# A change to a kernel

A Trainium2 kernel in raw Bass. Each change is traced through the code before it is run; then its result is given, and at the end why.

## The inputs

From the reference program:

~~~python
kernel_name = 'mk_gnn_resnorm_d1_gnn_r8_98109c'
_drawn_inputs = setup_inputs
def setup_inputs(seed: int=0):
    np.random.seed(seed)
    _w = jnp.asarray
    def _rec_inputs():
        import jax
        import jax.numpy as jnp
        _gk = jax.random.key(seed)
        x = -8.776e-05 + 1 * jax.random.normal(jax.random.fold_in(_gk, 1), (12500, 128), jnp.float32)
        src = jax.random.randint(jax.random.fold_in(_gk, 2), (400000,), 0, 12500, jnp.int32)
        dst = jnp.minimum((12500 * jax.random.uniform(jax.random.fold_in(_gk, 3), (400000,)) ** 2.0).astype(jnp.int32), 99999)
        _o = jnp.argsort(dst, stable=True)
        src = src[_o]
        dst = dst[_o]
        edge_weight = jax.random.uniform(jax.random.fold_in(_gk, 12), (400000,), jnp.float32, 0.0, 12)
        return (x, src, dst, edge_weight)
    x, src, dst, edge_weight = _rec_inputs()
    def _L0_gnn_setup():
        import jax, jax.numpy as jnp
        import numpy as np
        import math
        N_ATOMS = 5000
        HIDDEN = 128
        NUM_RBF = 50
        CUTOFF = 10.0
        N_EDGES = 80000
        key = jax.random.key(seed)
        ks = jax.random.split(key, 12)
        s = lambda fan_in: 1.0 / np.sqrt(fan_in)
        inp = {'h': jax.random.normal(ks[0], (N_ATOMS, HIDDEN), dtype=jnp.float32), 'edge_index': jax.random.randint(ks[1], (2, N_EDGES), 0, N_ATOMS, dtype=jnp.int64), 'distances': jax.random.uniform(ks[2], (N_EDGES,), dtype=jnp.float32) * 12.0, 'fw1': jax.random.uniform(ks[3], (NUM_RBF, HIDDEN), jnp.float32, -s(NUM_RBF), s(NUM_RBF)), 'fb1': jnp.zeros((HIDDEN,), jnp.float32), 'fw2': jax.random.uniform(ks[4], (HIDDEN, HIDDEN), jnp.float32, -s(HIDDEN), s(HIDDEN)), 'fb2': jnp.zeros((HIDDEN,), jnp.float32), 'pw': jax.random.uniform(ks[5], (HIDDEN, HIDDEN), jnp.float32, -s(HIDDEN), s(HIDDEN)), 'pb': jnp.zeros((HIDDEN,), jnp.float32), 'mw1': jax.random.uniform(ks[6], (HIDDEN, HIDDEN), jnp.float32, -s(HIDDEN), s(HIDDEN)), 'mb1': jnp.zeros((HIDDEN,), jnp.float32), 'mw2': jax.random.uniform(ks[7], (HIDDEN, HIDDEN), jnp.float32, -s(HIDDEN), s(HIDDEN)), 'mb2': jnp.zeros((HIDDEN,), jnp.float32)}
        return inp
    _L0_gnn_all = _L0_gnn_setup()
    _L0_gnn_in = {k: v for k, v in _L0_gnn_all.items() if k in ('fw1', 'fb1', 'fw2', 'fb2', 'pw', 'pb', 'mw1', 'mb1', 'mw2', 'mb2')}
    del _L0_gnn_all
    return {'x': x, 'src': src, 'dst': dst, 'edge_weight': edge_weight, 'L0_gnn_fw1': _L0_gnn_in['fw1'], 'L0_gnn_fb1': _L0_gnn_in['fb1'], 'L0_gnn_fw2': _L0_gnn_in['fw2'], 'L0_gnn_fb2': _L0_gnn_in['fb2'], 'L0_gnn_pw': _L0_gnn_in['pw'], 'L0_gnn_pb': _L0_gnn_in['pb'], 'L0_gnn_mw1': _L0_gnn_in['mw1'], 'L0_gnn_mb1': _L0_gnn_in['mb1'], 'L0_gnn_mw2': _L0_gnn_in['mw2'], 'L0_gnn_mb2': _L0_gnn_in['mb2']}
def setup_inputs(seed=0):
    import zlib
    import numpy as np
    out = dict(_drawn_inputs(seed))
    spreads = {'L0_gnn_fb1': (0.0, 0.8),
     'L0_gnn_fb2': (0.0, 0.346),
     'L0_gnn_pb': (0.0, 0.432),
     'L0_gnn_mb1': (0.0, 0.512),
     'L0_gnn_mb2': (0.0, 0.1)}
    factors = {'edge_weight': 4.688, 'L0_gnn_fw1': 8.0, 'L0_gnn_fw2': 7.36, 'L0_gnn_pw': 3.245}
    for name, (base, spread) in spreads.items():
        noise = np.random.default_rng([zlib.crc32(name.encode()), seed]).standard_normal(out[name].shape)
        drawn = base * np.exp(spread * noise) if base else spread * noise
        out[name] = jnp.asarray(drawn.astype(out[name].dtype))
    for name, factor in factors.items():
        out[name] = (out[name] * factor).astype(out[name].dtype)
    return out
~~~

## The kernel

This version passes the check below. Parts that the changes do not touch are left out, as marked.

~~~python
import math
from contextlib import ExitStack
import concourse.bass as bass
from concourse import mybir
F32, I32, I16, BF16 = mybir.dt.float32, mybir.dt.int32, mybir.dt.int16, mybir.dt.bfloat16
ALU, ACT, AX = mybir.AluOpType, mybir.ActivationFunctionType, mybir.AxisListType
NODES, HIDDEN, EDGES = 12500, 128, 400000
RBF, CUTOFF, EPS = 50, 10.0, 1e-5
WIDTH = CUTOFF / RBF * 0.5
P = 128
ROW_COLS = (509, 660, 660, 660, 636)
ROW_FIRST = [P * sum(ROW_COLS[:g]) for g in range(len(ROW_COLS))]
MAX_COLS = max(ROW_COLS)
ROW_GROUPS = len(ROW_COLS)
STEPS = [cols.bit_length() for cols in ROW_COLS]
KEPT = (144, 192, 192, 192, 192)
MAX_KEPT = max(KEPT)
THIRDS = 3
ID_BITS = NODES.bit_length()
ID_MASK = (1 << ID_BITS) - 1
TABLE_ROWS = NODES
FAR = 2 * CUTOFF
NO_NODE = 65536.0
MACRO = 4
UNIT = 4 * MACRO
WINDOW = 64
AGG_COLS = 12800
WIDE = 512
ALL_WINDOWS = AGG_COLS // WIDE
TILES = 560
MACROS = TILES // MACRO
GROUP_STARTS = (0, 88, 200, 316, 436, TILES)
GROUPS = len(GROUP_STARTS) - 1
GROUP_SIZES = [GROUP_STARTS[k + 1] - GROUP_STARTS[k] for k in range(GROUPS)]
UNITS = -(-TILES // UNIT)
TABLE_TILES = TILES + 4
TABLE_SLOTS = TABLE_TILES * P
FIRST_EMPTIED = P
REST_EMPTIED = TABLE_TILES - FIRST_EMPTIED
SLOT_MACROS = 8
GATHERED_TILES = max(SLOT_MACROS * MACRO, 2 * UNIT)
EARLY = 2
CAUGHT_UP, AHEAD = 24, 4
def ahead(m):
    return SLOT_MACROS if m < CAUGHT_UP else AHEAD
def group_of(m):
    k = max(g for g in range(GROUPS) if GROUP_STARTS[g] <= MACRO * m)
    return k, MACRO * m - GROUP_STARTS[k]
SHARED = ((160, 4), (304, 2), (TILES, 1))
def sharing(m):
    return next(tiles for end, tiles in SHARED if MACRO * m < end)
ADDED_BY = [0]
for _m in range(MACROS):
    ADDED_BY.append(ADDED_BY[-1] + MACRO // sharing(_m))
ALL_TILES = EDGES // P
GENERAL_TILES = 125
ALL_GROUPS = ALL_TILES // GENERAL_TILES
ALL_UNITS = P // UNIT
CHUNK = 4
SLICE_NODES = P * CHUNK
SLICES = -(-NODES // SLICE_NODES)
CHUNK_ROWS = 125
CHUNK_NODES = CHUNK_ROWS * CHUNK
WHOLE_CHUNKS = NODES // CHUNK_NODES - 1
CHUNKS = WHOLE_CHUNKS + 2
HALF_NODES = CHUNK_NODES // 2
NODE_AFTER = (30, 41, 50, 57, 64, 70, 75, 80, 85, 90, 94, 98, 102, 106, 109, 113,
              116, 120, 123, 126, 129, 132, 135, 137, 139, 140)
ENDING = WHOLE_CHUNKS - 2
ROOTS = ((0, 4), (4, 8), (8, 12), (12, 16), (16, 20), (20, 22), (22, 24), (24, 26))
BATCH_OF = [next(b for b, (lo, hi) in enumerate(ROOTS) if lo <= i < hi) for i in range(CHUNKS)]
RING = 8
FB2, MB2, PB = range(3)
N_BIAS = 3
CLEARED, CLEARED_BY_DVE = 5, 3
ROOT_MAGIC = 1595932665.0
ROOT_STEPS = ((0.703952253 * 2.38924456, -0.703952253), (1.5, -0.5))
COS = [(-1) ** k / math.factorial(2 * k) for k in range(9)]
N_DROP, N_SHIFT0, N_PAIR = 0, 3, 3 + max(STEPS)
N_COUNT, N_ADDRESS, N_CHECK, N_LOAD = 3, 5, 7, 15
N_SELECT, N_ANGLE, N_COSINE, N_ROWS, N_TABLES = 17, 18, 19, 20, 22
MASKS_IN_SBUF = N_ADDRESS - N_SHIFT0
def start_of(k):
    return GROUP_STARTS[k - 1] // MACRO - 3
def slice_rows(i):
    return min(SLICE_NODES, NODES - i * SLICE_NODES) // CHUNK
def is_half(i):
    return i % CHUNKS >= WHOLE_CHUNKS
def per_row(i):
    return CHUNK // 2 if is_half(i) else CHUNK
def first_node(i):
    return i % CHUNKS * CHUNK_NODES - (HALF_NODES if i % CHUNKS == CHUNKS - 1 else 0)
# ... lines 93 to 107 left out
def build(nc, x, src, dst, edge_weight, fw1, fb1, fw2, fb2, pw, pb, mw1, mb1, mw2, mb2, out):
    ctx = ExitStack()
    with ctx:
        def sb(name, shape, dtype=F32):
            return ctx.enter_context(nc.sbuf_tensor(name, shape, dtype))
        def sem(name):
            return ctx.enter_context(nc.semaphore(name))
        proj = nc.dram_tensor("proj_rows", (TABLE_ROWS, HIDDEN), F32).ap()
# ... lines 116 to 185 left out
        before = sb("before", [P, ROW_GROUPS + 1])
# ... lines 187 to 217 left out
        gathered = sb("gathered", [P, GATHERED_TILES, P])
# ... lines 219 to 235 left out
            return ctx.enter_context(nc.psum_tensor(name, [P, 512], F32))
        ps_h = [bank("ps_h0"), bank("ps_h1")]
        ps_w = [bank("ps_w0"), bank("ps_w1")]
        ps_sum = bank("ps_sum")
        ps_prepare = ctx.enter_context(nc.psum_tensor("ps_prepare", [P, 1024], F32))
        ps_rows = ps_prepare[:, 0:512]
        moves_now = ps_prepare.bitcast(I32)[:, CHUNK:CHUNK + MAX_COLS]
        ps_node = bank("ps_node")
        ps_early_t, ps_early = ps_node, ps_sum
        def node_bank(i):
            return ps_rows if i % CHUNKS == WHOLE_CHUNKS else ps_node
        weights_loaded = sem("weights_loaded")
        biases_loaded = sem("biases_loaded")
        pb_loaded = sem("pb_loaded")
        biases_split = sem("biases_split")
        bias_placed = sem("bias_placed")
        biases_ready = sem("biases_ready")
        pw_loaded = sem("pw_loaded")
        const_built = sem("const_built")
        pool_step = sem("pool_step")
        dve_step = sem("dve_step")
        lanes_ready = sem("lanes_ready")
        banks_marked = sem("banks_marked")
        sums_cleared = sem("sums_cleared")
        dist_cleared = sem("dist_cleared")
        x_loaded = [sem(f"x_loaded{i}") for i in range(RING)]
        x_turned = sem("x_turned")
        x_t_ready = sem("x_t_ready")
        projected = sem("projected")
        proj_copied = sem("proj_copied")
        proj_stored = [sem(f"proj_stored{i}") for i in range(RING)]
        proj_table = sem("proj_table")
        edge_dist_loaded = sem("edge_dist_loaded")
        edge_ids_loaded = sem("edge_ids_loaded")
        edges_used = sem("edges_used")
        compacted = sem("compacted")
        rows_stored = sem("rows_stored")
        first_emptied = sem("first_emptied")
        rest_emptied = sem("rest_emptied")
        row_counted = sem("row_counted")
        starts_summed = sem("starts_summed")
        addressed = sem("addressed")
        first_pieces_loaded = sem("first_pieces_loaded")
        first_dist_stored = sem("first_dist_stored")
        pieces_loaded = sem("pieces_loaded")
        selected = sem("selected")
        dist_stored = sem("dist_stored")
        early_turned = sem("early_turned")
        early_t_ready = sem("early_t_ready")
        early_projected = sem("early_projected")
        early_ready = sem("early_ready")
        class Pass:
            def __init__(self, name, slots):
                self.src_ready = sem(name + "_src_ready")
                self.src_turned = sem(name + "_src_turned")
                self.src_taken = sem(name + "_src_taken")
                self.rows_ready = sem(name + "_rows_ready")
                self.turned = sem(name + "_turned")
                self.tables_ready = sem(name + "_tables_ready")
                self.dist_loaded = [sem(f"{name}_dist_loaded{i}") for i in range(2)]
                self.squared = sem(name + "_squared")
                self.rbf_ready = sem(name + "_rbf_ready")
                self.h_ready = sem(name + "_h_ready")
                self.act_ready = sem(name + "_act_ready")
                self.w_ready = sem(name + "_w_ready")
                self.gathered = [sem(f"{name}_gathered{i}") for i in range(slots)]
                self.msg_ready = sem(name + "_msg_ready")
                self.summed = sem(name + "_summed")
                self.added = sem(name + "_added")
        main = Pass("main", SLOT_MACROS)
        general = Pass("general", MACRO)
        beyond_flagged = sem("beyond_flagged")
        beyond_counted = sem("beyond_counted")
        outside_ready = sem("outside_ready")
        main_over = sem("main_over")
        general_slots_free = sem("general_slots_free")
        general_step = sem("general_step")
        general_rows_loaded = sem("general_rows_loaded")
        general_dist_stored = sem("general_dist_stored")
        wide_members = sem("wide_members")
        wide_moved = sem("wide_moved")
        agg_done = sem("agg_done")
        node_step = sem("node_step")
        node_h = sem("node_h")
        node_act_ready = sem("node_act_ready")
        node_out = sem("node_out")
        node_summed = sem("node_summed")
        node_scaled = sem("node_scaled")
        node_normed = sem("node_normed")
        halves_normed = sem("halves_normed")
        x_again = [sem(f"x_again{i}") for i in range(RING)]
        out_stored = [sem(f"out_stored{i}") for i in range(RING)]
        paused = sem("paused")
        def sums_part(i):
# ... lines 330 to 340 left out
        def _(sp):
# ... lines 342 to 379 left out
            for i in range(SLICES):
                sp.wait_ge(proj_copied, i + 1)
                for lo, hi in in_parts(slice_rows(i)):
                    sp.dma_start(slice_of(proj, i)[lo:hi, :], ring_of(i, lo, hi)).then_inc(proj_stored[i % RING], 16)
# ... lines 384 to 394 left out
            def prepare(m):
                for k in range(1, GROUPS):
# ... lines 397 to 399 left out
                    elif n == N_LOAD:
                        load_pieces(k)
                    elif n == N_SELECT:
# ... lines 403 to 463 left out
        def _(pool):
# ... lines 465 to 496 left out
            step(nc.gpsimd.memset(one_lanes[0:3, :], 1.0))
            for i, after in enumerate(NODE_AFTER):
                last = nc.gpsimd.memset(chunk_tile[:, first_node(i) // HALF_NODES:(first_node(i) + CHUNK_ROWS * per_row(i)) // HALF_NODES],
                                        float(P * MACRO * after))
            step(last)
            pool.sem_inc(const_built, 1)
            for table, values in ((fw2_sb, fw2), (mw1_sb, mw1), (mw2_sb, mw2)):
                nc.gpsimd.dma_start(table[:, :], values).then_inc(weights_loaded, 16)
            nc.gpsimd.dma_start(mb1_col[:, :], mb1.rearrange("(n a) -> n a", a=1)).then_inc(weights_loaded, 16)
            for half in range(2):
                nc.gpsimd.dma_start(fw1_halves[64 * half:64 * half + RBF, half, :], fw1).then_inc(weights_loaded, 16)
                nc.gpsimd.dma_start(fw1_halves[64 * half + RBF:64 * half + RBF + 1, half, :],
                                    fb1.rearrange("(a n) -> a n", a=1)).then_inc(weights_loaded, 16)
            def scatter_rows(g):
                pool.wait_ge(addressed, g + 1)
                pool.wait_ge(compacted, g + 1)
                nc.gpsimd.indirect_dma_start(
                    out=slot_tables, out_offset=bass.IndirectOffsetOnAxis(ap=address_i[:, 0:1], axis=0),
                    in_=pairs[:, 0:KEPT[g], :].rearrange("p s c -> p (s c)"), in_offset=None).then_inc(rows_stored, 16)
            def gather_tile(table, c, slot, done, rows=proj):
                nc.gpsimd.indirect_dma_start(
                    out=gathered[:, slot, :], out_offset=None, in_=rows,
                    in_offset=bass.IndirectOffsetOnAxis(ap=table[:, c:c + 1], axis=0)).then_inc(done, 16)
            pool.wait_ge(first_emptied, 16 * THIRDS)
            scatter_rows(0)
            pool.wait_ge(rows_stored, 16)
            nc.gpsimd.dma_start(thirds[:, :, :, :].rearrange("p t s c -> p t (s c)"), thirds_from(0))\
              .then_inc(first_pieces_loaded, 16)
            for i in range(CLEARED_BY_DVE, CLEARED):
                nc.gpsimd.memset(sums_part(i), 0.0).then_inc(sums_cleared, 1)
            pool.wait_ge(selected, 1)
            nc.gpsimd.dma_start(tile_dist[0:GROUP_SIZES[0], :], row_dist[0:GROUP_SIZES[0], :])\
              .then_inc(first_dist_stored, 16)
            def prepare(m):
                for k in range(1, GROUPS):
                    n = m - start_of(k)
                    if n == N_PAIR + 5:
                        if k == 1:
                            pool.wait_ge(rest_emptied, 16 * THIRDS)
                        scatter_rows(k)
            for m in range(MACROS):
                prepare(m)
                k, c = group_of(m)
                if c == 0:
                    pool.wait_ge(main.src_taken, k + 1)
                if m == EARLY:
# ... lines 543 to 548 stand in the diff
            pool.wait_ge(outside_ready, 1)
            outside = pool.value_load(outside_i[0:1, 0:1], min_val=0, max_val=2 * P)
            with pool.If(outside > 0):
                pool.wait_ge(main_over, 1)
                with pool.Fori(0, ALL_GROUPS) as k:
                    pool.wait_ge(general.tables_ready, k + 2)
                    for q in range(ALL_UNITS):
                        wait_apart(pool, general_slots_free, k * ALL_UNITS + (q + 1))
                        for j in range(MACRO):
                            for t in range(MACRO):
                                gather_tile(src_tab[0], UNIT * q + MACRO * j + t, MACRO * j + t,
                                            general.gathered[j])
        @block.scalar
        def _(act):
            for p in (main, general):
                act.sem_inc(p.squared, 1)
            def take_turned(i):
                act.wait_ge(x_turned, i + 1)
                if i >= 2:
                    act.wait_ge(projected, i - 1)
                n = CHUNK * slice_rows(i)
                nc.scalar.activation(x_t[:, i % 2, 0:n], ps_h[i % 2][:, 0:n], ACT.Copy)\
                  .then_inc(x_t_ready, 1)
            def put_bias(i):
                rows = slice_rows(i)
                nc.scalar.activation(ps_w[i % 2][0:rows, :].rearrange("p (j f) -> p j f", j=CHUNK),
                                     pb_bc[0:rows, :, :].to_broadcast([rows, CHUNK, P]), ACT.Copy)
            def zeros(n):
                return ones_cols[:, 0:WIDE].rearrange("p (a n) -> p a n", a=1).to_broadcast([P, n // WIDE, WIDE])
            act.wait_ge(const_built, 1)
            nc.scalar.activation(dist_bc[:, :, :, :].rearrange("p u m (a n) -> p (u m a) n", n=2 * P)
                                 .rearrange("p (b a) n -> p b (a n)", a=2), zeros(2 * MACRO * 2 * P), ACT.Copy,
                                 scale=0.0).then_inc(dist_cleared, 1)
            act.wait_ge(pb_loaded, 16)
            act.wait_ge(banks_marked, 1)
            for i in range(2):
                put_bias(i)
            take_turned(0)
            for i in range(SLICES):
                if i + 1 < SLICES:
                    take_turned(i + 1)
                act.wait_ge(projected, i + 1)
                rows = slice_rows(i)
                nc.scalar.activation(x_ring[0:rows, i % RING, :], ps_w[i % 2][0:rows, :], ACT.Copy)\
                  .then_inc(proj_copied, 1)
                if i + 2 < SLICES:
                    act.wait_ge(proj_copied, i + 1)
                    put_bias(i + 2)
            act.wait_ge(const_built, 4)
            act.wait_ge(biases_split, 1)
            for part in range(3):
                nc.scalar.dma_start(bias_lanes[part:part + 1, :, :], bias_parts[0:1, part, :, :])\
                  .then_inc(bias_placed, 16)
            def radial(p, unit, parity, loads, macros=MACRO):
                n = 2 * P * macros
                act.wait_ge(p.dist_loaded[parity], loads)
                nc.scalar.activation(square[:, 0:n], dist_bc[:, parity, 0:macros, :].rearrange("p m s -> p (m s)"),
                                     ACT.Square, bias=rbf_shift[:, 0:1], scale=rbf_scale[:, 0:1]).then_inc(p.squared, 1)
                act.wait_ge(p.squared, unit + 2)
                nc.scalar.activation(rbf[:, parity, 0:macros, :].rearrange("p m s -> p (m s)"), square[:, 0:n], ACT.Exp,
                                     scale=-1.0 / (2.0 * WIDTH * WIDTH)).then_inc(p.rbf_ready, 1)
            def silu(p, macro, parity):
                act.wait_ge(p.h_ready, macro + 1)
                nc.scalar.activation(act_t[:, parity, :], ps_h[parity][:, :], ACT.Silu).then_inc(p.act_ready, 1)
            def node_silu(i):
                act.wait_ge(node_h, i + 1)
                if i >= 1:
                    act.wait_ge(node_out, i)
                per, n = per_row(i), CHUNK_ROWS * per_row(i)
                nc.scalar.activation(node_act[:, 0:n].rearrange("f (j p) -> f j p", j=per),
                                     node_bank(i)[:, 0:n].rearrange("f (p j) -> f j p", j=per),
                                     ACT.Silu, bias=mb1_col[:, 0:1]).then_inc(node_act_ready, 1)
            def normalise(i):
                act.wait_ge(node_scaled, BATCH_OF[i] + 1 if i < CHUNKS else len(ROOTS) + i - CHUNKS + 1)
                for t in range(per_row(i)):
                    row = chunk_rows(i)[:, t * P:(t + 1) * P]
                    last = nc.scalar.activation(row, row, ACT.Identity, scale=rstd[0:CHUNK_ROWS, i % RING, t:t + 1],
                                                bias=shift[0:CHUNK_ROWS, i % RING, t:t + 1])
                last.then_inc(node_normed, 1)
            def nodes(m):
                for i, after in enumerate(NODE_AFTER):
                    at, place = rooted(i)
                    if i < ENDING - 1 and m == min(at + 3 + place, MACROS - 2):
                        normalise(i)
                    if i <= ENDING and m == after + 3:
                        node_silu(i)
            def early_turned_rows(m):
                act.wait_ge(early_turned, m + 1)
                nc.scalar.activation(x_t[:, m % 2, :], ps_early_t[:, :], ACT.Copy).then_inc(early_t_ready, 1)
            def early_rows(m):
                act.wait_ge(early_projected, m + 1)
                nc.scalar.activation(gathered[:, MACRO * m:MACRO * (m + 1), :].rearrange("p t f -> p (t f)"),
                                     ps_early[:, :], ACT.Copy).then_inc(early_ready, 1)
            for m in range(EARLY):
                early_turned_rows(m)
            act.wait_ge(lanes_ready, 1)
            radial(main, 0, 0, 32)
            early_rows(0)
            for m in range(MACROS):
                unit = m // MACRO + 1
                if unit < UNITS and m % MACRO == 2:
                    radial(main, unit, unit % 2, 32 * (unit // 2 + 1), min(MACRO, MACROS - MACRO * unit))
                silu(main, m, m % 2)
                if m + 1 < EARLY:
                    early_rows(m + 1)
                nodes(m)
            for m in range(MACROS, MACROS + 4):
                nodes(m)
            node_silu(ENDING + 1)
            normalise(ENDING - 1)
            node_silu(WHOLE_CHUNKS)
            normalise(ENDING)
            node_silu(WHOLE_CHUNKS + 1)
            normalise(ENDING + 1)
            act.wait_ge(halves_normed, normed(CHUNKS - 1))
            for lo, hi in out_parts(CHUNKS - 1):
                nc.scalar.dma_start(chunk_of(out, CHUNKS - 1)[lo:hi, :], chunk_rows(CHUNKS - 1, lo, hi))\
                  .then_inc(out_stored[(CHUNKS - 1) % RING], 16)
            act.wait_ge(outside_ready, 1)
            outside = act.value_load(outside_i[0:1, 0:1], min_val=0, max_val=2 * P)
            with act.If(outside > 0):
                with act.Fori(0, ALL_GROUPS * ALL_UNITS) as u:
                    radial(general, u, 0, 32 * (u + 1))
                    for j in range(MACRO):
                        silu(general, u * MACRO + j, j % 2)
                for i in range(CHUNKS, 2 * CHUNKS):
                    node_silu(i)
                    if not is_half(i):
                        normalise(i)
        @block.tensor
        def _(pe):
            pe.wait_ge(const_built, 2)
            for b in ps_w:
                for half in range(2):
                    last = nc.tensor.matmul(b[:, 2 * P * half:2 * P * (half + 1)], ident_halves[:, 0:P],
                                            ident_halves[:, 0:2 * P], start=(half == 0), stop=True,
                                            skip_group_check=True)
            last.then_inc(banks_marked, 1)
            def turn(i):
                pe.wait_ge(x_loaded[i % RING], 16 * slice_transfers(i))
                if i >= 2:
                    pe.wait_ge(x_t_ready, i - 1)
                rows = slice_rows(i)
                for t in range(CHUNK):
                    last = nc.tensor.transpose(ps_h[i % 2][:, t * rows:(t + 1) * rows],
                                               x_ring[0:rows, i % RING, t * P:(t + 1) * P], ident[0:rows, 0:rows])
                last.then_inc(x_turned, 1)
            def project(i):
                rows = slice_rows(i)
                pe.wait_ge(x_t_ready, i + 1)
                for t in range(CHUNK):
# ... lines 700 to 703 left out
            def sum_starts(g):
                pe.wait_ge(row_counted, g + 1)
                pe.wait_ge(main.tables_ready, g)
                nc.tensor.matmul(ps_rows[:, 0:1], all_ones[:, :], before[:, g:g + 1], start=True, stop=False)
                nc.tensor.matmul(ps_rows[:, 0:1], earlier[:, :], counts[:, g:g + 1], start=False, stop=True)
                nc.tensor.matmul(ps_rows[:, 1:2], all_ones[:, :], before[:, g + 1:g + 2], start=True, stop=True)\
# ... lines 710 to 726 left out
            def turn_rows(p, k, tiles):
                pe.wait_ge(p.rows_ready, k + 1)
                if p is main:
# ... lines 730 to 734 left out
                if p is main:
# ... lines 736 to 752 left out
            def sum_tiles(m):
                pe.wait_ge(main.msg_ready, m + 1)
                pe.wait_ge(main.added, ADDED_BY[m] + 1)
                if m == 0:
                    pe.wait_ge(early_ready, EARLY)
# ... lines 758 to 762 left out
                                            start=(t % n == 0), stop=(t % n == n - 1))
                last.then_inc(main.summed, 1)
            def node_first(i):
                if i % CHUNKS == WHOLE_CHUNKS:
                    pe.wait_ge(outside_ready, 1)
                elif i % CHUNKS == WHOLE_CHUNKS + 1:
                    pe.wait_ge(node_summed, i - 1)
                else:
                    pe.wait_ge(node_summed, i)
                first, n = first_node(i), CHUNK_ROWS * per_row(i)
                nc.tensor.matmul(node_bank(i)[:, 0:n], mw1_sb[:, :], agg[:, first:first + n],
                                 start=True, stop=True).then_inc(node_h, 1)
            def node_second(i):
                pe.wait_ge(node_act_ready, i + 1)
                rows, per = CHUNK_ROWS, per_row(i)
                nc.tensor.matmul(node_bank(i)[0:rows, 0:P * per], one_lanes[:, 0:rows], bias_rhs[:, MB2, 0:per, :],
                                 start=True, stop=False, skip_group_check=True)
                for t in range(per):
                    last = nc.tensor.matmul(node_bank(i)[0:rows, t * P:(t + 1) * P],
                                            node_act[:, t * rows:(t + 1) * rows], mw2_sb[:, :],
                                            start=False, stop=True, skip_group_check=True)
                last.then_inc(node_out, 1)
            def nodes(m):
                for i, after in enumerate(NODE_AFTER[:ENDING + 1]):
                    if m == after + 3:
                        node_second(i)
                    if m == after + 2:
                        pe.wait_ge(main.added, ADDED_BY[after] + 1)
                        node_first(i)
                if m == NODE_AFTER[ENDING + 1] + 1:
                    pe.wait_ge(main.added, ADDED_BY[NODE_AFTER[ENDING + 1]] + 1)
                    node_first(ENDING + 1)
                if m == MACROS - 1:
                    node_second(ENDING + 1)
            turn(0)
            turn(1)
            pe.wait_ge(pw_loaded, 16)
            for i in range(SLICES):
                project(i)
                if i + 2 < SLICES:
                    turn(i + 2)
                if i == 1:
                    pe.wait_ge(const_built, 3)
                    sum_starts(0)
                if i == SLICES - 5:
                    turn_src(main, 0, GROUP_SIZES[0])
            def early_turn(m):
                pe.wait_ge(main.gathered[m], 16 * MACRO)
                if m >= 1:
                    pe.wait_ge(early_t_ready, m)
                for t in range(MACRO):
                    last = nc.tensor.transpose(ps_early_t[:, t * P:(t + 1) * P], gathered[:, MACRO * m + t, :],
                                               ident[:, :])
                last.then_inc(early_turned, 1)
            turn_rows(main, 0, GROUP_SIZES[0])
            for m in range(EARLY):
                early_turn(m)
            pe.wait_ge(weights_loaded, 16 * 8)
            pe.wait_ge(biases_ready, 1)
            def prepare(m):
                for k in range(1, GROUPS):
                    n = m - start_of(k)
                    if n == N_COUNT + 1:
                        sum_starts(k)
                    elif n == N_ANGLE + 1:
                        turn_src(main, k, GROUP_SIZES[k])
                    elif n == N_ROWS + 1:
                        turn_rows(main, k, GROUP_SIZES[k])
            for m in range(start_of(1), 0):
                prepare(m)
            def early_project(m):
                pe.wait_ge(early_t_ready, m + 1)
                if m >= 1:
                    pe.wait_ge(early_ready, m)
                nc.tensor.matmul(ps_early[:, :], one_lanes[:, 0:P], bias_rhs[:, PB, :, :], start=True, stop=False,
                                 skip_group_check=True)
                for t in range(MACRO):
                    last = nc.tensor.matmul(ps_early[:, t * P:(t + 1) * P], x_t[:, m % 2, t * P:(t + 1) * P],
                                            pw_sb[:, :], start=False, stop=True, skip_group_check=True)
                last.then_inc(early_projected, 1)
            early_project(0)
            for m in range(2):
                first_layer(main, m, 0, 1)
            for m in range(MACROS):
                second_layer(main, m, m)
                if m + 1 < EARLY:
                    early_project(m + 1)
                if m >= 1:
                    sum_tiles(m - 1)
                if m + 2 < MACROS:
                    first_layer(main, m + 2, (m + 2) // MACRO % 2, (m + 2) // MACRO + 1)
                prepare(m)
                nodes(m)
                if m == FLAGGED_AT + 2:
                    pe.wait_ge(beyond_flagged, 1)
                    nc.tensor.matmul(ps_rows[:, 0:1], all_ones[:, :], bad[:, :], start=True, stop=True)\
                      .then_inc(beyond_counted, 1)
            sum_tiles(MACROS - 1)
            pe.wait_ge(main.added, ADDED_BY[NODE_AFTER[WHOLE_CHUNKS]] + 1)
            node_first(WHOLE_CHUNKS)
            node_second(WHOLE_CHUNKS)
            pe.wait_ge(main.added, ADDED_BY[MACROS] + 1)
            node_first(WHOLE_CHUNKS + 1)
            node_second(WHOLE_CHUNKS + 1)
            pe.wait_ge(outside_ready, 1)
            outside = pe.value_load(outside_i[0:1, 0:1], min_val=0, max_val=2 * P)
            with pe.If(outside > 0):
                with pe.Fori(0, ALL_GROUPS) as k:
                    turn_src(general, k, P)
                    turn_rows(general, k, P)
                    for q in range(ALL_UNITS):
                        for j in range(MACRO):
                            macro = k * (P // MACRO) + (MACRO * q + j)
                            first_layer(general, j, 0, k * ALL_UNITS + (q + 1))
                            second_layer(general, macro, j)
                            wait_apart(pe, general.msg_ready, macro + 1)
                            with pe.Fori(0, ALL_WINDOWS) as w:
                                pe.wait_ge(wide_members, macro * ALL_WINDOWS + w + 1)
                                for t in range(MACRO):
                                    last = nc.tensor.matmul(
                                        ps_sum[:, 0:WIDE], message[:, j % 2, t * P:(t + 1) * P],
                                        gathered[:, UNIT + MACRO * t:UNIT + MACRO * (t + 1), :],
                                        start=(t == 0), stop=(t == MACRO - 1))
                                last.then_inc(general.summed, 1)
                pe.wait_ge(agg_done, 1)
                for i in range(CHUNKS, 2 * CHUNKS):
                    node_first(i)
                    node_second(i)
        @block.vector
        def _(dve):
            at = {"n": 0, "base": 0, "sem": dve_step}
            def step(ins):
                at["n"] += 1
                ins.then_inc(at["sem"], 1)
            def settle():
                if not isinstance(at["base"], int) or at["base"] + at["n"] > 0:
                    dve.wait_ge(at["sem"], at["base"] + at["n"])
# ... lines 900 to 997 left out
            def sum_counts(g):
                settle()
                done(V.tensor_tensor(before[:, g + 1:g + 2], before[:, g:g + 1], counts[:, g:g + 1], ALU.add))
# ... lines 1001 to 1033 left out
            def tables_src(p):
                if p is main:
# ... lines 1036 to 1042 left out
            def tables_angle(p):
# ... lines 1044 to 1048 left out
                if p is main:
# ... lines 1050 to 1062 left out
            def tables_rows(p, k):
                step(V.scalar_tensor_tensor(out=row_cut[:, :], in0=row_dist[:, :], scalar=CUTOFF, in1=row_a[:, :],
                                            op0=ALU.is_le, op1=ALU.mult))
                if p is main:
# ... lines 1067 to 1074 left out
                if p is main:
# ... lines 1076 to 1082 left out
            def take_tables(p, k, parity, tiles):
                dve.wait_ge(p.turned, k + 1)
                step(V.tensor_copy(dst_tab[parity][:, 0:tiles], ps_rows[:, P:P + tiles]))
                step(V.tensor_copy(cut_tab[parity][:, 0:tiles], ps_rows[:, 2 * P:2 * P + tiles]))
                if p is main:
                    step(V.tensor_copy(base_tab[parity][0:1, 0:tiles], ps_rows[0:1, 3 * P:3 * P + tiles]))
                settle()
                dve.sem_inc(p.tables_ready, 1)
                if p is main:
                    done(V.scalar_tensor_tensor(out=reach_t[:, 0:tiles], in0=cut_tab[parity][:, 0:tiles], scalar=0.0,
                                                in1=dst_tab[parity][:, 0:tiles], op0=ALU.not_equal, op1=ALU.mult))
                    done(V.tensor_reduce(reach[:, :], reach_t[:, 0:tiles], op=ALU.max, axis=AX.X))
                    done(V.tensor_scalar(reach[:, :], reach[:, :], float(WINDOW), None, ALU.is_ge))
                    done(V.tensor_tensor(bad[:, :], bad[:, :], reach[:, :], ALU.max))
            def prepare(k, n):
                if n == N_ADDRESS:
                    address_rows(k)
                if 0 <= n < 3:
                    drop_far(k, n)
                elif N_SHIFT0 <= n < N_PAIR:
                    shift_by(k, n - N_SHIFT0)
                elif n == N_PAIR:
                    pair_up(k)
                if n == N_COUNT:
                    sum_counts(k)
                elif n == N_CHECK:
                    check_rows(k)
                    mark_kept(k)
                elif n == N_SELECT:
                    select_ids(k)
                    select_dist(k)
                elif n == N_ANGLE:
                    tables_src(main)
                    tables_angle(main)
                elif n == N_COSINE:
                    tables_cosine()
                elif n == N_ROWS:
                    take_src(main, k, k % 2, GROUP_SIZES[k])
                    tables_rows(main, k)
                elif n == N_TABLES:
                    take_tables(main, k, k % 2, GROUP_SIZES[k])
            def make_member(m, t):
                k, c = group_of(m)
                c += t
                V.tensor_scalar(member[:, m % 2, t, :], iota_f[:, 0:WINDOW], dst_tab[k % 2][:, c:c + 1],
                                cut_tab[k % 2][:, c:c + 1], ALU.is_equal, ALU.mult)
            def messages(p, macro, n, slot, gathers, early=False):
                dve.wait_ge(p.w_ready, macro + 1)
                if early:
                    dve.wait_ge(early_ready, macro + 1)
                else:
                    dve.wait_ge(p.gathered[slot], gathers)
                V.tensor_tensor(message[:, n % 2, :], ps_w[n % 2][:, :],
                                gathered[:, MACRO * slot:MACRO * (slot + 1), :].rearrange("p t f -> p (t f)"),
                                ALU.mult).then_inc(p.msg_ready, 1)
            def window_starts(m):
                k, c = group_of(m)
                _, starts = nc.values_load_multi_w_load_instructions(
                    base_tab[k % 2][0:1, c:c + MACRO:sharing(m)], engines=[mybir.EngineType.DVE], min_val=0,
                    max_val=AGG_COLS - WINDOW,
                    skip_runtime_bounds_check_because="targets are not negative, and tables_rows bounds their minimum from above")
                return starts
            def add_tile(m, t, start):
                if t == 0:
                    dve.wait_ge(main.summed, m + 1)
                dve.wait_ge(main.added, ADDED_BY[m] + t + 1)
                V.tensor_tensor(agg[:, bass.ds(start, WINDOW)], agg[:, bass.ds(start, WINDOW)],
                                ps_sum[:, WINDOW * t:WINDOW * (t + 1)], ALU.add).then_inc(main.added, 1)
            def residual(i):
                dve.wait_ge(node_out, i + 1)
                dve.wait_ge(x_again[i % RING], 16 * (i // RING + 1))
                row = chunk_rows(i)
                V.scalar_tensor_tensor(out=row, in0=row, scalar=2.0, in1=node_bank(i)[0:CHUNK_ROWS, 0:P * per_row(i)],
                                       op0=ALU.mult, op1=ALU.add).then_inc(node_summed, 1)
            def statistics(i):
                dve.wait_ge(node_summed, i + 1)
                for t in range(per_row(i)):
                    last = V.bn_stats(stats[:, t, :], x_ring[:, i % RING, t * P:(t + 1) * P])
                done(last)
                for t in range(per_row(i)):
                    last = V.bn_aggr(mean_var[:, i % RING, t, :], stats[:, t, :])
                step(last)
            def roots(first, chunks):
                of = slice(first % RING, first % RING + chunks)
                settle()
                done(V.tensor_scalar(var_eps[:, of, :], mean_var[:, of, :, 1], EPS, None, ALU.add))
                done(V.tensor_scalar(root_i[:, of, :], var_i[:, of, :], -0.5, ROOT_MAGIC, ALU.mult, ALU.add))
                for n, (a, b) in enumerate(ROOT_STEPS):
                    done(V.tensor_tensor(root_sq[:, of, :], root[:, of, :], root[:, of, :], ALU.mult))
                    done(V.scalar_tensor_tensor(out=root_sq[:, of, :], in0=root_sq[:, of, :], scalar=b,
                                                in1=var_eps[:, of, :], op0=ALU.mult, op1=ALU.mult))
                    done(V.scalar_tensor_tensor(out=rstd[:, of, :] if n else root[:, of, :], in0=root_sq[:, of, :],
                                                scalar=a, in1=root[:, of, :], op0=ALU.add, op1=ALU.mult))
                done(V.scalar_tensor_tensor(out=shift[:, of, :], in0=mean_var[:, of, :, 0], scalar=-1.0,
                                            in1=rstd[:, of, :], op0=ALU.mult, op1=ALU.mult))
                dve.sem_inc(node_scaled, 1)
            def normalise(i):
# ... lines 1180 to 1192 left out
            def prepare_first():
# ... lines 1194 to 1196 left out
                step(V.memset(before[:, 0:1], 0.0))
# ... lines 1198 to 1230 left out
            for m in range(MACROS - 1):
                messages(main, m, m, m % SLOT_MACROS, 64 * (m // SLOT_MACROS + 1), m < EARLY)
# ... lines 1233 to 1252 left out
            messages(main, m, m, m % SLOT_MACROS, 64 * (m // SLOT_MACROS + 1))
# ... lines 1254 to 1269 left out
            at["sem"], at["n"], at["base"] = general_step, 0, 0
            outside = dve.value_load(outside_i[0:1, 0:1], min_val=0, max_val=2 * P)
            with dve.If(outside > 0):
# ... lines 1273 to 1276 left out
                with dve.Fori(0, ALL_GROUPS) as k:
# ... lines 1278 to 1285 left out
                    for q in range(ALL_UNITS):
                        for j in range(MACRO):
# ... lines 1288 to 1292 left out
                            with dve.Fori(0, ALL_WINDOWS) as w:
                                now = macro * ALL_WINDOWS + w
                                for t in range(MACRO):
                                    last = V.tensor_scalar(
                                        gathered[:, UNIT + MACRO * t:UNIT + MACRO * (t + 1), :]
# ... lines 1298 to 1312 left out
                at["sem"], at["n"], at["base"] = node_step, 0, 0
# ... lines 1314 to 1337 left out
~~~

## The check

Each version is built for the chip and then run in the instruction-level simulator with its race detector on. The run must end, and the outputs must be finite and agree with the reference within bounds. A version can fail by a data race, a semaphore race, a deadlock, NaN or inf, wrong values, a read of memory that it has not written, or a refusal by the build. The simulator fills memory that was never written with NaN and refuses most reads of bytes that still belong to an earlier tile.

## Change 1, to the kernel above

~~~diff
--- before.py
+++ after.py
@@ -543,6 +543,9 @@
                     pool.wait_ge(proj_table, 1)
                 if m >= ahead(m):
                     pool.wait_ge(main.msg_ready, m - ahead(m) + 1)
+                if m >= CAUGHT_UP:
+                    before = m - 1
+                    pool.wait_ge(main.gathered[before % SLOT_MACROS], 64 * (before // SLOT_MACROS) + 48)
                 for t in range(MACRO):
                     gather_tile(src_tab[k % 2], c + t, MACRO * (m % SLOT_MACROS) + t,
                                 main.gathered[m % SLOT_MACROS], x if m < EARLY else proj)
~~~

### Trace

1. The diff has one hunk, in the Pool queue's `for m in range(MACROS)` loop. For `m >= CAUGHT_UP` (24) it sets a Python name `before = m - 1` and adds `pool.wait_ge(main.gathered[before % SLOT_MACROS], 64 * (before // SLOT_MACROS) + 48)` ahead of the four `gather_tile` calls. It touches the semaphores `main.gathered[0..7]`; no buffer, bank or shape changes.

2. Name check. `before = sb("before", [P, ROW_GROUPS + 1])` is a variable of `build`. The new assignment stands inside the Pool block's function `def _(pool)`, so it creates a local of that function. The tensor `before` is used in `sum_starts` (tensor block) and `sum_counts`, `prepare_first` (vector block), which close over `build`'s variable. Does the Pool function read `before` earlier, which would raise an unbound-local error? The printed Pool lines show no such read; lines 465 to 496 are left out, and nothing printed points to one. The other blocks keep the tensor.

3. Increments on `main.gathered[s]`. `gather_tile` ends in `.then_inc(done, 16)`, four per macro, so 64 per macro use. Macro b uses slot b % 8 for its (b // 8 + 1)-th time; after it completes the semaphore holds 64 * (b // 8) + 64. The new threshold is 64 * (b // 8) + 48, that is three tiles' worth of the four.

4. Values by hand. m = 24: b = 23, slot 7, threshold 64*2+48 = 176; the semaphore reaches 192 when macro 23 is complete. m = 80: b = 79, slot 7, 64*9+48 = 624, full value 640. m = 139: b = 138, slot 2, 64*17+48 = 1136, full 1152. All are reachable from gathers already issued on the same queue, with nothing later needed, so no deadlock comes from the count.

5. Can different increments meet the wait? The four gathers of macro b are all in flight on one semaphore. Each DMA runs on up to 16 SDMA engines that finish independently, each posting +1, and the Trainium skill's DMA page says an intermediate value does not tell which bytes have landed. So 48 of 64 may be made of parts of all four DMAs: 12 engines' increments from each, or three whole DMAs of any choice. A wait at 176 while a fourth DMA is outstanding is met by an ambiguous set of increments.

6. Does an earlier wait already make 48 certain? The neighbour `pool.wait_ge(main.msg_ready, m - ahead(m) + 1)` at m = 24 is `msg_ready >= 21`, so macros 0 to 20 have been read by the vector engine. Macro 23's gathers are not covered. For slot 7 the previous completed count, 128 from macro 15, is covered, since message 15 waited for `main.gathered[7] >= 128`. That leaves the partial 48 from four unordered gathers, and the ambiguity stands.

7. What depends on the wait? The data consumer is `dve.wait_ge(p.gathered[slot], gathers)` with 64 * (m // 8 + 1), the full count, so data reads in `messages` remain safe. Overwrites of slot m % 8 are guarded by `msg_ready >= m - 3`, stronger than m - 8 + 1. No data race or wrong value follows; the new wait only throttles.

8. Are existing waits of the kernel of this partial kind? `pool.wait_ge(rows_stored, 16)` stands after one scatter. `early_turn` waits `16 * MACRO`, the full count. `weights_loaded` waits 16 * 8: three tables, mb1 and four half loads, eight transfers, full. `radial` takes 32 per load; the loader lines are left out, but the parity semaphores suggest full counts. Shown waits are on complete counts at points where no later increment is in flight, which suits a detector that objects to waits satisfiable by several sets.

9. Are multiple increments to one semaphore in flight fine by themselves? Yes here: the four gathers share it, and a wait for all 64 is met only by all. At m = 24 the new wait needs 48 of the 64, with the fourth DMA's increment unordered against it. This is exactly an increment that is not ordered with a wait.

10. Build side: `pool.wait_ge` with a Python int on an existing semaphore has the form used elsewhere. Index `before % SLOT_MACROS` is 0 to 7 within eight semaphores. The general branch uses `general.gathered`, untouched.

11. Weighing: the count terminates, data stays guarded, the name is shadowed only locally. The one fault is the partial threshold over four concurrent DMAs on one semaphore, first met at m = 24 on slot 7 at 176. The forecast is a semaphore race reported there; the remaining chance is that the detector accepts a partial wait whose result no data depends on.

Verdict before the run: it fails with a semaphore race (chance of passing: 14 in 100).

### Result

The version failed with a semaphore race.

~~~text
SemaphoreRace: Pool (I-1093) waits for semaphore $174 main_gathered7 >= 176, which can be met by Pool (I-1080) (incremented it to 144), Pool (I-1083) (incremented it to 160), Pool (I-1086) (incremented it to 176) and also by Pool (I-1083) (incremented it to 160), Pool (I-1086) (incremented it to 176), Pool (I-1089) (incremented it to 192): on hardware the wait may pass after either.
~~~

## Trying a fix

Steps 5 and 9 found it: `main_gathered7 >= 176` is step 4's threshold for m = 24. I-1080, I-1083, I-1086 or I-1083, I-1086, I-1089 supply its 48. A repair can count all four of macro 23's gathers: 192. No other printed wait has a partial count.

~~~diff
--- before.py
+++ after.py
@@ -546,5 +546,5 @@
                 if m >= CAUGHT_UP:
                     before = m - 1
-                    pool.wait_ge(main.gathered[before % SLOT_MACROS], 64 * (before // SLOT_MACROS) + 48)
+                    pool.wait_ge(main.gathered[before % SLOT_MACROS], 64 * (before // SLOT_MACROS) + 64)
                 for t in range(MACRO):
                     gather_tile(src_tab[k % 2], c + t, MACRO * (m % SLOT_MACROS) + t,
~~~

At m = 24 the wait becomes 192, which only all twelve gathers of macros 7, 15 and 23 can supply. Slot 7's next increments belong to macro 31 and are issued after this wait. The last threshold is 1152 at m = 139, exactly reachable. The throttle stays, holding macro m until macro m - 1 has landed. The awaited gathers are already issued, so no deadlock is expected; a second hidden fault is the small remaining risk. Chance of passing: 95 in 100.

The patched version passed the check.

The run confirms the first try: with 64 in place of 48 the race is gone and no other fault showed, though the patched version was not run on a chip. The patch cures the fault, since the wait now counts all that macro `m - 1` adds. It gives up the overlap that the change left open: the fourth gather of macro `m - 1` can no longer be outstanding when macro m's gathers are issued.

## Why change 1 failed

Here an increment that the wait does not count is safe only when ordered after the wait or after the increments it counted; four gathers in flight give neither. Before the change, `messages` took the full 64 per use, and `msg_ready` held back a slot's next gathers.

On a chip (not run) the wait could pass on any three, but no printed read relies on it: `messages` still waits for the full 64 per use and `msg_ready` guards the overwrite. Only the throttle becomes imprecise.

The trace in hindsight. The forecast was right. Steps 5 and 6 decided it, and both hold. Step 2 leaned on left-out Pool lines for the shadowed name `before`; the failing run got past it as far as this wait, and the patched version, which keeps the name, passed. Step 8 drew its picture of the passing waits partly from loader lines that are left out. Its last sentence is also too wide: Pool's wait on `main.msg_ready` can stand while later messages are raising that semaphore, and it is safe because the Vector queue raises it in order, so those increments come after the counted ones. Step 11's doubt, that a partial wait with no dependent data might be accepted, is settled: the checker objects all the same.

To carry over. When a wait is added on a semaphore that several operations raise, check that every increment it does not count is ordered after the wait or after the increments it counts. For DMAs in flight together with no such order, the threshold must take in all of them; a partial count names no particular transfer.
